# Splitting the expert weights into f16 high and low parts during attention: the work moved between engines, with a small reordering on VectorE

A Trainium2 kernel in raw Bass, reviewed for correctness before it was run.

## The reference

~~~python
import numpy as np
import jax
import jax.numpy as jnp
def _softmax(x, axis=-1):
    return jax.nn.softmax(x, axis=axis)
def _gelu(x):
    return jax.nn.gelu(x, approximate=True)
def _silu(x):
    return jax.nn.silu(x)
def _sigmoid(x):
    return jax.nn.sigmoid(x)
def _layernorm(x, axis=-1, eps=1e-05):
    m = jnp.mean(x, axis=axis, keepdims=True)
    v = jnp.var(x, axis=axis, keepdims=True)
    return (x - m) / jnp.sqrt(v + eps)
def _scatter_add(tgt, idx, src, axis=0):
    return tgt.at[idx].add(src)
def _segment_sum(src, seg, n):
    return jax.ops.segment_sum(src, seg, n)
kernel_name = 'mk_decoder_preln_d1_seqx_r4_0f9587'
def setup_inputs(seed: int=0):
    np.random.seed(seed)
    _w = jnp.asarray
    def _rec_inputs():
        import jax
        import jax.numpy as jnp
        _rk = jax.random.key(seed)
        x = 0.5 + 0.2887 * jax.random.normal(jax.random.fold_in(_rk, 1), (4, 512, 512), jnp.float32)
        _lenS = 512 - jax.random.randint(jax.random.fold_in(_rk, 7), (4,), 0, max(1, 512 // 4) + 1, jnp.int32)
        _lenS2 = 512 - jax.random.randint(jax.random.fold_in(_rk, 8), (4,), 0, max(1, 512 // 4) + 1, jnp.int32)
        _ctx_512P = jax.random.normal(jax.random.fold_in(_rk, 11), (4, 16, 128), jnp.float32)
        _ctx_512c = jax.random.dirichlet(jax.random.fold_in(_rk, 511), 0.3 * jnp.ones((16,), jnp.float32), (4, 512))
        _ctx_512t = jnp.einsum('bsk,bkd->bsd', _ctx_512c, _ctx_512P)
        _ctx_512t = _ctx_512t * jax.lax.rsqrt(jnp.mean(jnp.square(_ctx_512t)) + 1e-12) * 0.953939
        ctx_512 = 7.22013e-05 + 1.00017 * (_ctx_512t + 0.3 * jax.random.normal(jax.random.fold_in(_rk, 611), (4, 512, 128), jnp.float32))
        return (x, ctx_512)
    x, ctx_512 = _rec_inputs()
    def _L0_attn_setup():
        import jax, jax.numpy as jnp
        import numpy as np
        D_MODEL = 512
        N_HEADS = 16
        N_KV_HEADS = 4
        D_K = D_MODEL // N_HEADS
        KV_REP = N_HEADS // N_KV_HEADS
        def _rotate_half(u):
            u1, u2 = jnp.split(u, 2, axis=-1)
            return jnp.concatenate([-u2, u1], axis=-1)
        def _rope(q, k):
            T, d = (q.shape[2], q.shape[3])
            half = d // 2
            inv_freq = 1.0 / 10000.0 ** (jnp.arange(half, dtype=jnp.float32) / half)
            ang = jnp.arange(T, dtype=jnp.float32)[:, None] * inv_freq[None, :]
            cos = jnp.tile(jnp.cos(ang), (1, 2))[None, None]
            sin = jnp.tile(jnp.sin(ang), (1, 2))[None, None]
            q = q * cos + _rotate_half(q) * sin
            k = k * cos + _rotate_half(k) * sin
            return (q, k)
        key = jax.random.key(seed)
        ks = jax.random.split(key, 9)
        B, T = (4, 512)
        s = 0.02
        return {'x': jax.random.normal(ks[0], (B, T, D_MODEL), jnp.float32), 'wq_w': jax.random.normal(ks[1], (D_MODEL, N_HEADS * D_K), jnp.float32) * s, 'wq_b': jnp.zeros((N_HEADS * D_K,), jnp.float32), 'wk_w': jax.random.normal(ks[2], (D_MODEL, N_KV_HEADS * D_K), jnp.float32) * s, 'wk_b': jnp.zeros((N_KV_HEADS * D_K,), jnp.float32), 'wv_w': jax.random.normal(ks[3], (D_MODEL, N_KV_HEADS * D_K), jnp.float32) * s, 'wv_b': jnp.zeros((N_KV_HEADS * D_K,), jnp.float32), 'o_w': jax.random.normal(ks[4], (D_MODEL, D_MODEL), jnp.float32) * s, 'o_b': jnp.zeros((D_MODEL,), jnp.float32)}
    _L0_attn_all = _L0_attn_setup()
    _L0_attn_in = {k: v for k, v in _L0_attn_all.items() if k in ('wq_w', 'wq_b', 'wk_w', 'wk_b', 'wv_w', 'wv_b', 'o_w', 'o_b')}
    del _L0_attn_all
    def _L0_xattn_setup():
        import jax, jax.numpy as jnp
        import numpy as np
        P_ASEM = 0.6
        key = jax.random.key(seed)
        k1, k2, k3 = jax.random.split(key, 3)
        B, N, D = (8, 512, 128)
        x = jax.random.normal(k1, (B, N, D), dtype=jnp.float32)
        adj = jax.random.uniform(k2, (B, N, N), dtype=jnp.float32)
        bound = 1.0 / np.sqrt(2 * D)
        W = jax.random.uniform(k3, (1, 2 * D), dtype=jnp.float32, minval=-bound, maxval=bound)
        b = jnp.zeros((1,), dtype=jnp.float32)
        return {'x': x, 'adj': adj, 'W': W, 'b': b}
    _L0_xattn_all = _L0_xattn_setup()
    _L0_xattn_in = {k: v for k, v in _L0_xattn_all.items() if k in ('W', 'b')}
    del _L0_xattn_all
    def _L0_ffn_setup():
        import jax, jax.numpy as jnp
        import numpy as np
        from jax import lax
        TOP_K = 2
        N_EXPERTS = 8
        key = jax.random.key(seed)
        ks = jax.random.split(key, 7)
        B, S, H, I, E = (4, 512, 512, 352, N_EXPERTS)
        s_h = 1.0 / np.sqrt(H)
        s_i = 1.0 / np.sqrt(I)
        return {'hidden_states': jax.random.normal(ks[0], (B, S, H), jnp.float32), 'gate_w': jax.random.normal(ks[1], (E, H), jnp.float32) * s_h, 'w1': jax.random.normal(ks[2], (E, H, 2 * I), jnp.float32) * s_h, 'w2': jax.random.normal(ks[3], (E, I, H), jnp.float32) * s_i, 'sw1': jax.random.normal(ks[4], (I, H), jnp.float32) * s_h, 'sw2': jax.random.normal(ks[5], (I, H), jnp.float32) * s_h, 'sw3': jax.random.normal(ks[6], (H, I), jnp.float32) * s_i}
    _L0_ffn_all = _L0_ffn_setup()
    _L0_ffn_in = {k: v for k, v in _L0_ffn_all.items() if k in ('gate_w', 'w1', 'w2', 'sw1', 'sw2', 'sw3')}
    del _L0_ffn_all
    return {'x': x, 'ctx_512': ctx_512, 'L0_attn_wq_w': _L0_attn_in['wq_w'], 'L0_attn_wq_b': _L0_attn_in['wq_b'], 'L0_attn_wk_w': _L0_attn_in['wk_w'], 'L0_attn_wk_b': _L0_attn_in['wk_b'], 'L0_attn_wv_w': _L0_attn_in['wv_w'], 'L0_attn_wv_b': _L0_attn_in['wv_b'], 'L0_attn_o_w': _L0_attn_in['o_w'], 'L0_attn_o_b': _L0_attn_in['o_b'], 'L0_xattn_W': _L0_xattn_in['W'], 'L0_xattn_b': _L0_xattn_in['b'], 'L0_ffn_gate_w': _L0_ffn_in['gate_w'], 'L0_ffn_w1': _L0_ffn_in['w1'], 'L0_ffn_w2': _L0_ffn_in['w2'], 'L0_ffn_sw1': _L0_ffn_in['sw1'], 'L0_ffn_sw2': _L0_ffn_in['sw2'], 'L0_ffn_sw3': _L0_ffn_in['sw3']}
def reference(x, ctx_512, L0_attn_wq_w, L0_attn_wq_b, L0_attn_wk_w, L0_attn_wk_b, L0_attn_wv_w, L0_attn_wv_b, L0_attn_o_w, L0_attn_o_b, L0_xattn_W, L0_xattn_b, L0_ffn_gate_w, L0_ffn_w1, L0_ffn_w2, L0_ffn_sw1, L0_ffn_sw2, L0_ffn_sw3):
    import jax
    import jax.numpy as jnp
    def _L0_attn_ref(x, wq_w, wq_b, wk_w, wk_b, wv_w, wv_b, o_w, o_b):
        import jax, jax.numpy as jnp
        import numpy as np
        D_MODEL = 512
        N_HEADS = 16
        N_KV_HEADS = 4
        D_K = D_MODEL // N_HEADS
        KV_REP = N_HEADS // N_KV_HEADS
        def _rotate_half(u):
            u1, u2 = jnp.split(u, 2, axis=-1)
            return jnp.concatenate([-u2, u1], axis=-1)
        def _rope(q, k):
            T, d = (q.shape[2], q.shape[3])
            half = d // 2
            inv_freq = 1.0 / 10000.0 ** (jnp.arange(half, dtype=jnp.float32) / half)
            ang = jnp.arange(T, dtype=jnp.float32)[:, None] * inv_freq[None, :]
            cos = jnp.tile(jnp.cos(ang), (1, 2))[None, None]
            sin = jnp.tile(jnp.sin(ang), (1, 2))[None, None]
            q = q * cos + _rotate_half(q) * sin
            k = k * cos + _rotate_half(k) * sin
            return (q, k)
        B, T, _ = x.shape
        Q = (x @ wq_w + wq_b).reshape(B, T, N_HEADS, D_K).transpose(0, 2, 1, 3)
        K = (x @ wk_w + wk_b).reshape(B, T, N_KV_HEADS, D_K).transpose(0, 2, 1, 3)
        V = (x @ wv_w + wv_b).reshape(B, T, N_KV_HEADS, D_K).transpose(0, 2, 1, 3)
        Q, K = _rope(Q, K)
        K = jnp.repeat(K, KV_REP, axis=1)
        V = jnp.repeat(V, KV_REP, axis=1)
        scores = jnp.einsum('bhtd,bhTd->bhtT', Q, K)
        causal = jnp.triu(jnp.ones((T, T), bool), k=1)
        scores = jnp.where(causal, -jnp.inf, scores)
        attn = jax.nn.softmax(scores / jnp.sqrt(jnp.float32(D_K)), axis=-1)
        out = jnp.einsum('bhtT,bhTd->bhtd', attn, V)
        out = out.transpose(0, 2, 1, 3).reshape(B, T, N_HEADS * D_K)
        return out @ o_w + o_b
    def _L0_xattn_ref(x, adj, W, b):
        import jax, jax.numpy as jnp
        import numpy as np
        P_ASEM = 0.6
        D = x.shape[-1]
        Wi = W[:, :D]
        Wj = W[:, D:]
        si = jnp.einsum('bnd,d->bn', x, Wi[0])
        sj = jnp.einsum('bnd,d->bn', x, Wj[0])
        xij = jax.nn.sigmoid(si[:, :, None] + sj[:, None, :] + b[0])
        return P_ASEM * xij + (1.0 - P_ASEM) * adj
    def _L0_ffn_ref(hidden_states, gate_w, w1, w2, sw1, sw2, sw3):
        import jax, jax.numpy as jnp
        import numpy as np
        from jax import lax
        TOP_K = 2
        N_EXPERTS = 8
        B, S, H = hidden_states.shape
        x = hidden_states.reshape(-1, H)
        T = x.shape[0]
        logits = jnp.einsum('th,eh->te', x.astype(jnp.float32), gate_w.astype(jnp.float32))
        scores = jax.nn.softmax(logits, axis=-1)
        topk_w, topk_idx = lax.top_k(scores, TOP_K)
        topk_w = topk_w / (topk_w.sum(-1, keepdims=True) + 1e-20)
        topk_w = topk_w.astype(hidden_states.dtype)
        cw = jnp.zeros((T, N_EXPERTS), hidden_states.dtype).at[jnp.arange(T)[:, None], topk_idx].add(topk_w)
        def body(acc, ew):
            w1e, w2e, cwe = ew
            h = x @ w1e
            g, u = jnp.split(h, 2, axis=-1)
            y = jax.nn.silu(g) * u @ w2e
            return (acc + cwe[:, None] * y, None)
        moe, _ = lax.scan(body, jnp.zeros_like(x), (w1, w2, cw.T))
        moe = moe.reshape(B, S, H)
        shared = jnp.einsum('bsi,hi->bsh', jax.nn.silu(jnp.einsum('bsh,ih->bsi', hidden_states, sw1)) * jnp.einsum('bsh,ih->bsi', hidden_states, sw2), sw3)
        return moe + shared
    x = x + _L0_attn_ref(_layernorm(x, axis=-1), L0_attn_wq_w, L0_attn_wq_b, L0_attn_wk_w, L0_attn_wk_b, L0_attn_wv_w, L0_attn_wv_b, L0_attn_o_w, L0_attn_o_b)
    x = x + _L0_xattn_ref(ctx_512, _layernorm(x, axis=-1), L0_xattn_W, L0_xattn_b)
    x = x + _L0_ffn_ref(_layernorm(x, axis=-1), L0_ffn_gate_w, L0_ffn_w1, L0_ffn_w2, L0_ffn_sw1, L0_ffn_sw2, L0_ffn_sw3)
    return x
_drawn_inputs = setup_inputs
def setup_inputs(seed=0):
    import zlib
    import numpy as np
    out = dict(_drawn_inputs(seed))
    spreads = {'L0_attn_wq_b': (0.0, 0.59),
     'L0_attn_wk_b': (0.0, 0.8),
     'L0_attn_wv_b': (0.0, 0.1),
     'L0_attn_o_b': (0.0, 0.1)}
    factors = {}
    for name, (base, spread) in spreads.items():
        noise = np.random.default_rng([zlib.crc32(name.encode()), seed]).standard_normal(out[name].shape)
        drawn = base * np.exp(spread * noise) if base else spread * noise
        out[name] = jnp.asarray(drawn.astype(out[name].dtype))
    for name, factor in factors.items():
        out[name] = (out[name] * factor).astype(out[name].dtype)
    return out
~~~

## The kernel before

This version passed the check below.

Parts that the change does not touch are left out, as marked.

~~~python
from contextlib import ExitStack
import concourse.bass as bass
from concourse import mybir
F32 = mybir.dt.float32
F16 = mybir.dt.float16
BF16 = mybir.dt.bfloat16
I32 = mybir.dt.int32
U32 = mybir.dt.uint32
ALU = mybir.AluOpType
ACT = mybir.ActivationFunctionType
AX = mybir.AxisListType
B, T, D = 4, 512, 512
P = 128
NT = T // P
KC = D // P
HEADS, KVH, DK = 16, 4, 32
REP = HEADS // KVH
CTX = 128
NE, FF = 8, 352
TOK = B * T
TT = TOK // P
RT = (2 * TOK + NE * (P - 1)) // P
ST = TT // 2
FCH = [(0, 128), (128, 128), (256, 96)]
W1N = KC * 2 * FF
W2N = len(FCH) * D
WN = 2 * (W1N + W2N)
WSCALE = 256.0
EPS = 1e-5
MAGIC = 0x5F3759DF
NEWTON = 13
N_LN = 2 + NEWTON
N_ROPE = 4 * 5
N_AFTER = 2 * N_LN + 2 + NT
SLAB = 3
ARENA = 9552
NPAR = 8
PAIRS = KVH * NT * 2
CHUNK = [4, 0, 1, 2, 3]
PROJ_BANK = [6, 7, 6, 7, 6]
V_BANK = [7, 6]
GROUP_BANK = [4, 6, 4, 6]
OUT_BANK = [5, 7, 5, 7]
ROW_BANK = [0, 2, 6]
XT_BANK = [6, 7, 0, 1]
NQKV = D + 2 * P
# ... lines 47 to 50 left out
class Chain:
    def __init__(self, eng, sem, base=0):
        self.eng, self.sem, self.base, self.n = eng, sem, base, 0
    def link(self, ins, carrier=None):
        self.n += 1
        ins.then_inc(self.sem, 1)
# ... lines 57 to 60 left out
def decoder_kernel(nc, x, ctx, wq, wk, wv, bqk, bv, wo, bo, wi, wj, b_x, gate, w1, w2, cosT, sinT,
# ... lines 62 to 65 left out
    SC = float(DK) ** -0.5
    with ExitStack() as stack:
        def sb(name, shape, dt):
            return stack.enter_context(nc.sbuf_tensor(name, shape, dt))
        def sem(name):
            return stack.enter_context(nc.semaphore(name))
        W = sb("W", [P, (NE + 1) * WN], F16)
# ... lines 73 to 117 left out
        V = take("w", NT * P).rearrange("p (t d) -> p t d", t=NT)
# ... lines 119 to 136 left out
        ps = stack.enter_context(nc.psum_tensor("ps", [P, 8, 512], F32))
# ... lines 138 to 168 left out
        m_ok = sem("m_ok")
        mt_ps = sem("mt_ps")
        nmhi_ok = sem("nmhi_ok")
        nmlo_ok = sem("nmlo_ok")
        p_ok = sem("p_ok")
        mask_ok = sem("mask_ok")
        pv_ok = sem("pv_ok")
        oT_ok = sem("oT_ok")
        oTp_ok = sem("oTp_ok")
        wo_in = sem("wo_in")
        wo_hi_ok = sem("wo_hi_ok")
        wo_ok = sem("wo_ok")
        xrb_ok = sem("xrb_ok")
        op_ps = sem("op_ps")
        x2_ok = sem("x2_ok")
        x3_ok = sem("x3_ok")
        h3_ok = sem("h3_ok")
        whi_ok = sem("whi_ok")
        wlo_ok = sem("wlo_ok")
        row_in = [sem(f"row_in{i}") for i in range(B)]
        wqkv_hi_ok = sem("wqkv_hi_ok")
        rc_ok = sem("rc_ok")
        ch_ln = sem("ch_ln")
        ch_rope = sem("ch_rope")
        vc_ok = sem("vc_ok")
        ch_op = sem("ch_op")
        b_in = [sem(f"b_in{i}") for i in range(2)]
        x3_in = [sem(f"x3_in{i}") for i in range(2)]
        y_out = [sem(f"y_out{i}") for i in range(2)]
        bt_ps = sem("bt_ps")
        bhi_ok = sem("bhi_ok")
        blo_ok = sem("blo_ok")
        up_ps = sem("up_ps")
        silu_ok = sem("silu_ok")
        act_ok = sem("act_ok")
        at_ps = sem("at_ps")
        ahi_ok = sem("ahi_ok")
        alo_ok = sem("alo_ok")
        dn_ps = sem("dn_ps")
        y_ok = sem("y_ok")
        lg_ps = sem("lg_ps")
        lg_ok = sem("lg_ok")
# ... lines 211 to 258 left out
        LG = lsr[:, 0:TT * NE].rearrange("p (t e) -> p t e", t=TT)
        sidx = lsr[:, TT * NE:2 * TT * NE].bitcast(U32).rearrange("p (t e) -> p t e", t=TT)
        R = lsr[:, 2 * TT * NE:].rearrange("p (t e) -> p t e", t=TT)
        cmt = lsr[:, 0:RT * NE].rearrange("p (i e) -> p i e", i=RT)
        EX = takeb(TT * NE).rearrange("p (t e) -> p t e", t=TT)
# ... lines 264 to 284 left out
        def static(v):
            return isinstance(v, int)
        def w_cols(off, o, n, rows_=P):
            return W[0:rows_, off + o:off + o + n] if static(off) else W[0:rows_, bass.ds(off + o, n)]
        def dram_rows(t_, base, n=P):
# ... lines 290 to 301 left out
        def batches(eng, stage_fn):
# ... lines 303 to 306 left out
            stage_fn(B - 1)
        def has(b, ahead):
            return not static(b) or 0 <= b + ahead < B
        first_rows = -(-(WN // 2) // D)
# ... lines 311 to 316 left out
        def _(sp):
# ... lines 318 to 324 left out
            def load_stacks(b):
                sp.wait_ge(pair_ok, 2 * PAIRS * b)
                sp.wait_ge(rope_ok, 5 * b + 1)
                for c in range(KVH):
                    k_hi, k_lo = qk_hi[32 * c:32 * c + 32, 4, :], qk_lo[32 * c:32 * c + 32, 4, :]
                    for at, src in ((0, k_hi), (32, k_hi), (64, k_lo)):
                        sp.dma_start(Kst[at:at + 32, c, :], src).then_inc(kst_in, 16)
                sp.wait_ge(rope_ok, 5 * b + 5)
                for r in range(REP):
                    q_hi, q_lo = qk_hi[32 * r:32 * r + 32, 0:4, :], qk_lo[32 * r:32 * r + 32, 0:4, :]
                    for at, src in ((0, q_hi), (32, q_lo), (64, q_hi)):
                        sp.dma_start(Qst[at:at + 32, r:HEADS:REP, :], src).then_inc(qst_in, 16)
            def load_negmax(b):
                sp.wait_ge(nmhi_ok, b + 1)
# ... lines 339 to 353 left out
            for lo, n, src in ((0, D, wq), (D, P, wk), (D + P, P, wv)):
                sp.dma_start(wstage[:, :, lo:lo + n], src.rearrange("(k p) n -> p k n", p=P)).then_inc(wqkv_in, 16)
            for dst, src in ((bqk_sb[:, 0:5], bqk), (cos_sb, cosT), (sin_sb, sinT), (bv_sb, bv), (wj_sb, wj),
                             (wi_sb[:, 0:1], wi), (bx_sb[:, 0:1], b_x), (bo_sb, bo)):
                sp.dma_start(dst, src).then_inc(par_in, 16)
            sp.dma_start(wo_stage, wo.rearrange("(k p) n -> p k n", p=P)).then_inc(wo_in, 16)
            load_ctx(0)
# ... lines 361 to 363 left out
            with sp.Fori(0, RT) as i:
                sp.dma_start(disp[bass.ds(i * P, P), :], zero).then_inc(zeroed, 16)
            def batch(b):
                load_negmax(b)
# ... lines 368 to 391 left out
            def tiles(base, n, mode):
# ... lines 393 to 395 left out
                dst, dst0 = {"shared": (xsd, 0), "routed": (yd, 0), "final": (out_rows, first * P)}[mode]
                def load(i, slot, src=src, src0=src0):
                    if not (static(i) and i + fb < 2):
                        sp.wait_ge(bt_ps, i + (base - 1))
                    sp.dma_start(bx[:, slot, :], dram_rows(src, i * P + src0)).then_inc(b_in[slot], 16)
                def step(i, k, h):
                    if not static(i) or i + 2 < n:
# ... lines 403 to 405 left out
                    if not static(i) or i >= 2:
                        sp.wait_ge(y_ok, i + (fb - 1))
                        sp.dma_start(dram_rows(dst, i * P + (dst0 - 2 * P)), yb[:, k, :]).then_inc(y_out[k], 16)
                        if mode == "final":
                            sp.wait_ge(fin_ok, i - 1)
# ... lines 411 to 417 left out
                    if mode == "shared":
                        for u in units_at[i]:
                            load_half(2 + u)
                def load_half(u):
                    if u < 2 * (NE + 1 - SLAB):
                        sp.wait_ge(wlo_ok, 2 * SLAB + u - 1)
                        s, half = SLAB + u // 2, u % 2
                        o, _, cols, r = halves[half]
                        sp.dma_start(stage[:, o:o + cols].rearrange("p (k n) -> p k n", n=r),
                                     (w1, w2)[half][s].rearrange("(k p) n -> p k n", p=P)).then_inc(stage_sp[half], 16)
                if mode != "final":
                    for i in range(2):
# ... lines 430 to 444 left out
        def _(pool):
# ... lines 446 to 453 left out
                               pattern=[[-1, P]], channel_multiplier=1).then_inc(consts_ok, 1)
            pool.wait_ge(consts_ok, 3)
            pool.tensor_copy(identb, ident[:, :]).then_inc(consts_ok, 1)
            def rope_cos(b):
                for k in range(5):
                    pool.wait_ge(qb_ok, 5 * b + k + 1)
                    pool.wait_ge(rope_ok, 5 * b + max(0, k - 1))
                    pool.tensor_tensor(t1[:, k % 2, :], qb[:, k % 2, :], cos_sb, ALU.mult).then_inc(t1_ok, 1)
            def add_bias(b):
                pool.wait_ge(xr_in, 16 * b + 16)
                for t in range(NT):
                    pool.tensor_tensor(xr[:, t, :], xr[:, t, :], bo_sb, ALU.add).then_inc(xrb_ok, 1)
            def select(b):
                for u in range(PAIRS):
                    wait_apart(pool, p_ok, PAIRS * b + u + 1, pool_waits)
                    blk = pT[:, u % 4, :, 0:P]
                    pool.affine_select(out=blk, in_=blk, compare_op=ALU.is_ge, fill=0.0, base=0,
                                       pattern=[[0, 2], [1, P]], channel_multiplier=-1).then_inc(mask_ok, 1)
            def load_expert(s):
                for h in range(2):
                    if not (static(s) and s == 0):
                        pool.wait_ge(wlo_ok, s * 2 + (h - 1))
                    src = (w1, w2)[h]
                    src = src[s:s + 1] if static(s) else src[bass.ds(s, 1)]
                    o, _, n, r = halves[h]
                    pool.dma_start(stage[:, o:o + n].rearrange("p (k n) -> p k n", n=r),
                                   src.rearrange("o (k p) n -> p (o k) n", p=P)).then_inc(stage_in[h], 16)
            pool.wait_ge(par_in, 16 * NPAR)
            rope_cos(0)
            pool.wait_ge(wqkv_ok, 1)
            pool.wait_ge(qst_in, 16 * 3 * REP)
            load_expert(0)
            def batch(b):
                if has(b, 1):
                    rope_cos(b + 1)
                select(b)
                add_bias(b)
                if has(b, 1):
                    load_expert(b + 1)
            batches(pool, batch)
            pool.wait_ge(st_out, 16 * 2 * NT * B)
            pool.memset(lt_b, 1.0).then_inc(pz, 1)
            pool.memset(on_b, 1.0).then_inc(bconst, 1)
            pool.wait_ge(pz, 3)
            pool.affine_select(out=lt_b, in_=lt_b, compare_op=ALU.is_gt, fill=0.0, base=0,
                               pattern=[[1, P]], channel_multiplier=-1).then_inc(bconst, 1)
            for dst, pattern in ((iota8, [[0, TT], [1, NE]]), (it128, [[0, NE], [P, 16]]), (itile, [[1, RT], [0, NE]])):
                pool.iota(dst, pattern=pattern, base=0, channel_multiplier=0,
                          allow_small_or_imprecise_dtypes=True).then_inc(bconst, 1)
            pool.wait_ge(zeroed, 16 * RT)
            pool.wait_ge(route_ok, 1)
            for t in range(TT):
                if t % NT == 0:
                    pool.wait_ge(row_in[t // NT], 16)
                for c in range(2):
                    pool.indirect_dma_start(disp[:, :], bass.IndirectOffsetOnAxis(ap=slot_i[:, c, t:t + 1], axis=0),
                                            rows16[:, t, :], None).then_inc(sc_out[int(t >= first_rows)], 16)
            for k in range(2):
                pool.wait_ge(y_out[k], 16 * ((ST + RT + 1 - k) // 2))
            pool.wait_ge(dn_ps, ST + RT)
            for t in range(ST):
                if t >= 2:
                    pool.wait_ge(fin_ok, t - 1)
                    pool.wait_ge(y_ok, ST + RT + t - 1)
                for c in range(2):
                    pool.indirect_dma_start(gd[:, t % 2, c, :], None, yd[:, :],
# ... lines 520 to 526 left out
        def _(a):
            def project(b):
                a.wait_ge(proj_ok, 7 * b)
                for t in range(NT):
                    a.wait_ge(xt_ok, NT * b + t + 1)
                    a.activation(xhi[:, :, t * P:(t + 1) * P],
                                 ps[:, XT_BANK[t], :].rearrange("p (k t) -> p k t", k=KC), ACT.Copy).then_inc(xhi_ok, 1)
                if static(b) and b == 0:
                    a.wait_ge(par_in, 16 * NPAR)
                for k in range(5):
                    a.wait_ge(proj_ok, 7 * b + k + 1)
                    a.wait_ge(rope_ok, 5 * b + max(0, k - 1))
                    a.activation(qb[:, k % 2, :], ps[:, PROJ_BANK[k], :], ACT.Identity,
                                 bias=bqk_sb[:, CHUNK[k]:CHUNK[k] + 1], scale=1.0 / WSCALE).then_inc(qb_ok, 1)
            def context(b):
                a.wait_ge(ctxT_ps, b + 1)
                a.activation(ctxT, ps[:, 4, :], ACT.Copy).then_inc(ctxT_ok, 1)
                a.wait_ge(sj_ps, b + 1)
                a.wait_ge(sib_ok, b + 1)
# ... lines 546 to 548 left out
                for t in range(NT):
                    a.activation(th[:, t, :], ps[:, 4, :], ACT.Tanh, bias=sib[:, t:t + 1], scale=0.5).then_inc(th_ok, 1)
            def negmax(b):
                a.wait_ge(mt_ps, b + 1)
                a.wait_ge(nm_in, 32 * b)
                a.activation(nm_hi[0:HEADS, :], ps[0:HEADS, 5, :], ACT.Copy, scale=-1.0).then_inc(nmhi_ok, 1)
            def exps(b):
                for u in range(PAIRS):
                    n = T - P * (u // 2 % NT)
                    a.wait_ge(pair_ok, PAIRS * (2 * b + 1) + u + 1) if static(b) else \
                        a.wait_ge(pair_ok, b * (2 * PAIRS) + (PAIRS + u + 1))
                    if not static(b) or PAIRS * b + u >= 4:
                        if static(b) or u >= 4:
                            a.wait_ge(pv_ok, PAIRS * b + (u - 3))
                        else:
                            a.wait_ge(pv_ok, PAIRS * b)
                    a.activation(pT[:, u % 4, :, 0:n], ps[:, 2 * (u % 2):2 * (u % 2) + 2, 0:n], ACT.Exp, scale=SC)\
                        .then_inc(p_ok, 1)
            def high_part(s, half):
                o, dst, n, _ = halves[half]
                if static(s) and s > SLAB:
                    a.wait_ge(stage_sp[half], (s - SLAB) * 16)
                    if s >= NE - 1:
                        a.wait_ge(sc_out[0], 32 * first_rows)
                    if s == NE:
                        a.wait_ge(sc_out[1], 32 * (TT - first_rows))
                else:
                    a.wait_ge(stage_in[half], s * 16 + 16)
                a.activation(w_cols(s * WN, dst, n), stage[:, o:o + n], ACT.Copy, scale=WSCALE).then_inc(whi_ok, 1)
            a.wait_ge(wqkv_in, 48)
            a.activation(wqkv_hi[:, :, 0:D], wstage[:, :, 0:D], ACT.Copy, scale=WSCALE)
            a.activation(wqkv_hi[:, :, D:NQKV], wstage[:, :, D:NQKV], ACT.Copy, scale=WSCALE).then_inc(wqkv_hi_ok, 1)
            project(0)
            def copy_values(b):
                a.wait_ge(v_ok, 2 * b + 2)
                a.wait_ge(pv_ok, PAIRS * b)
                a.activation(V, Vn, ACT.Copy).then_inc(vc_ok, 1)
            copy_values(0)
            a.wait_ge(wo_in, 16)
            a.activation(wo_hi, wo_stage, ACT.Copy, scale=WSCALE).then_inc(wo_hi_ok, 1)
            def batch(b):
                negmax(b)
                if has(b, 1):
                    project(b + 1)
                exps(b)
                context(b)
                if has(b, 1):
                    copy_values(b + 1)
                    for half in range(2):
                        high_part(b, half)
            batches(a, batch)
            def router():
                def step(i, k):
                    a.wait_ge(bt_ps, i + 1)
                    if not static(i) or i >= 2:
                        a.wait_ge(lg_ps, i - 1)
                    a.activation(bhi[:, k, :, :], ps[:, 6 * k, :].rearrange("p (k t) -> p k t", k=KC), ACT.Copy)\
                        .then_inc(bhi_ok, 1)
                step(0, 0)
                step(1, 1)
                with a.Fori(1, TT // 2) as j:
                    step(j * 2, 0)
                    step(j * 2 + 1, 1)
            def tiles(base, n, mode):
                fb = base - TT
                def hi_part(i, k):
                    a.wait_ge(bt_ps, i + (base + 1))
                    if static(i) and i + fb < 2:
                        a.wait_ge(lg_ps, TT)
                    else:
                        a.wait_ge(up_ps, i + (fb - 1))
                    a.activation(bhi[:, k, :, :], ps[:, 0, :].rearrange("p (k t) -> p k t", k=KC), ACT.Copy)\
                        .then_inc(bhi_ok, 1)
                def step(i, k, h):
# ... lines 623 to 636 left out
                    if mode == "routed" and (not static(i) or i >= 2):
                        a.wait_ge(dn_ps, i + (fb - 1))
                        a.wait_ge(y_out[k], h * 16 + (fb // 2 - 1) * 16)
                        a.activation(yb[:, k, :], ps[:, 6, :], ACT.Copy, scale=1.0 / WSCALE).then_inc(y_ok, 1)
                    if mode == "shared":
                        if i == 0:
# ... lines 643 to 654 left out
        def _(v):
            def newton(ch, mv_, nw_):
# ... lines 657 to 661 left out
                for _ in range(3):
                    ch.link(v.tensor_tensor(tmp, y, y, ALU.mult))
                    ch.link(v.tensor_tensor(tmp, tmp, half, ALU.mult))
                    ch.link(v.scalar_tensor_tensor(out=y, in0=tmp, scalar=1.5, in1=y, op0=ALU.add, op1=ALU.mult))
            def norm_stats(ch, src, st, mv_):
                for t in range(NT):
                    ins = v.bn_stats(st[:, t, :], src[:, t, :])
# ... lines 669 to 686 left out
            def low_parts_of_rows(b):
                for t in range(NT):
                    v.wait_ge(xhi_ok, NT * b + t + 1)
                    v.tensor_tensor(xlo[:, :, t * P:(t + 1) * P],
                                    ps[:, XT_BANK[t], :].rearrange("p (k t) -> p k t", k=KC),
                                    xhi[:, :, t * P:(t + 1) * P], ALU.subtract).then_inc(xlo_ok, 1)
            def rotate(b):
                ch = Chain(v, ch_rope, b * N_ROPE)
                wait_apart(v, vc_ok, b, v_waits)
                v.wait_ge(kst_in, 16 * 3 * KVH * b)
                v.wait_ge(qst_in, 16 * 3 * REP * b)
                for k in range(6):
# ... lines 699 to 701 left out
                    if k >= 1:
                        c = CHUNK[k - 1]
                        v.tensor_tensor(qk_lo[:, c, :], rot, qk_hi[:, c, :], ALU.subtract).then_inc(rope_ok, 1)
                    if k < 5:
                        ch.link(exchange)
# ... lines 707 to 713 left out
            def values(b):
                for half in range(2):
                    v.wait_ge(proj_ok, 7 * b + 6 + half)
                    for i in range(2):
                        ins = v.scalar_tensor_tensor(out=Vn[:, 2 * half + i, :],
                                                     in0=ps[:, V_BANK[half], i * P:(i + 1) * P], scalar=1.0 / WSCALE,
                                                     in1=bv_sb, op0=ALU.mult, op1=ALU.add)
                    ins.then_inc(v_ok, 1)
            def maxima(b):
                for u in range(PAIRS):
                    t, hp = u // (HEADS // 2), u % (HEADS // 2)
                    v.wait_ge(pair_ok, b * (2 * PAIRS) + (u + 1))
                    if u == 0:
                        v.wait_ge(mt_ps, b)
                    bank = ROW_BANK[u % 3]
                    v.tensor_reduce(m[:, t, 2 * hp:2 * hp + 2], ps[:, bank:bank + 2, 0:P * (t + 1)],
                                    AX.X, ALU.max).then_inc(m_ok, 1)
                v.wait_ge(nmhi_ok, b + 1)
                v.scalar_tensor_tensor(out=nm_lo[0:HEADS, :], in0=ps[0:HEADS, 5, :], scalar=-1.0,
                                       in1=nm_hi[0:HEADS, :], op0=ALU.mult, op1=ALU.subtract).then_inc(nmlo_ok, 1)
            def normalise(b, c):
                v.wait_ge(pv_ok, PAIRS * b + (8 * c + 8))
                v.wait_ge(oTp_ok, KVH * b + c)
                rc0 = 2 * c + 1
                v.reciprocal(recip, ps[:, GROUP_BANK[c] + 1, :]).then_inc(rc_ok, 1)
                v.wait_ge(rc_ok, b * (2 * KVH) + rc0)
                v.tensor_tensor(recip, ps[:, GROUP_BANK[c], :], recip, ALU.mult).then_inc(oT_ok, 1)
                v.wait_ge(oT_ok, KVH * b + (c + 1))
                v.tensor_copy(oT_hi[:, c, :], recip).then_inc(rc_ok, 1)
                v.wait_ge(rc_ok, b * (2 * KVH) + (rc0 + 1))
                v.tensor_tensor(oT_lo[:, c, :], recip, oT_hi[:, c, :], ALU.subtract).then_inc(oTp_ok, 1)
            def context(b):
                v.wait_ge(si_ps, b + 1)
                v.wait_ge(th_ok, NT * b)
                v.tensor_scalar(sib, ps[:, 5, 0:NT], bx_sb[:, 0:1], 0.5, ALU.add, ALU.mult).then_inc(sib_ok, 1)
            def add_output(b, t):
                v.wait_ge(op_ps, NT * b + (t + 1))
                v.wait_ge(xrb_ok, NT * b + (t + 1))
                v.scalar_tensor_tensor(out=xr[:, t, :], in0=ps[:, OUT_BANK[t], :], scalar=1.0 / WSCALE,
                                       in1=xr[:, t, :], op0=ALU.mult, op1=ALU.add).then_inc(x2_ok, 1)
            def after_chain(b):
                return Chain(v, ch_op, b * N_AFTER)
            def x2_stats(b, ch):
                v.wait_ge(x2_ok, NT * b + NT)
                norm_stats(ch, xr, stats2, mv2)
                newton(ch, mv2, nw2)
                ch.link(v.tensor_tensor(lnB, mv2[:, :, 0], nw2[:, 3, :], ALU.mult))
                v.tensor_scalar(lnA, nw2[:, 3, :], 0.4, 1.0, ALU.mult, ALU.add)
# ... lines 762 to 774 left out
            def form_h3(b, ch):
# ... lines 776 to 780 left out
                assert ch.n == N_AFTER, ch.n
            def low_part(s, half):
                o, dst, n, _ = halves[half]
                v.wait_ge(whi_ok, s * 2 + (half + 1))
                v.scalar_tensor_tensor(out=w_cols(s * WN, dst + n, n), in0=stage[:, o:o + n], scalar=WSCALE,
                                       in1=w_cols(s * WN, dst, n), op0=ALU.mult, op1=ALU.subtract).then_inc(wlo_ok, 1)
            v.memset(Kst[96:98, :, :], 1.0).then_inc(kones_ok, 1)
            norm_x(0)
            low_parts_of_rows(0)
            v.wait_ge(wqkv_hi_ok, 1)
            v.scalar_tensor_tensor(out=wqkv_lo.rearrange("p k n -> p (k n)"), in0=stage[:, 0:KC * NQKV], scalar=WSCALE,
                                   in1=wqkv_hi.rearrange("p k n -> p (k n)"), op0=ALU.mult,
                                   op1=ALU.subtract).then_inc(wqkv_ok, 1)
            v.wait_ge(par_in, 16 * NPAR)
            rotate(0)
            values(0)
            norm_x(1)
            v.wait_ge(wo_hi_ok, 1)
            v.scalar_tensor_tensor(out=wo_lo, in0=wo_stage, scalar=WSCALE, in1=wo_hi, op0=ALU.mult,
                                   op1=ALU.subtract).then_inc(wo_ok, 1)
            def batch(b):
                maxima(b)
                if has(b, 1):
                    low_parts_of_rows(b + 1)
                    rotate(b + 1)
                    values(b + 1)
                ch = after_chain(b - 1) if has(b, -1) else None
                if ch:
                    x2_stats(b - 1, ch)
                normalise(b, 0)
                if ch:
                    form_x3(b - 1, ch)
                normalise(b, 1)
                normalise(b, 2)
                if ch:
                    x3_stats(b - 1, ch)
                normalise(b, 3)
                context(b)
                if ch:
                    form_h3(b - 1, ch)
                add_output(b, 0)
                if has(b, 1):
                    low_part(b, 0)
                if has(b, 2):
                    xch = x_chain(b + 2)
                    x_stats(b + 2, xch)
                add_output(b, 1)
                if has(b, 2):
                    newton(xch, mv, nw)
                if has(b, 1):
                    low_part(b, 1)
                add_output(b, 2)
                if has(b, 2):
                    x_divide()
                add_output(b, 3)
            batches(v, batch)
            rch = Chain(v, r_dve)
            v.wait_ge(g_in, 16)
            rch.link(v.tensor_scalar(g_f, g_f, WSCALE, None, ALU.mult))
            v.memset(ps[96:P, 5, 2 * P:3 * P], 0.0).then_inc(g_ok, 1)
            rch.link(v.tensor_copy(g_hi, g_f))
            v.tensor_tensor(g_lo, g_f, g_hi, ALU.subtract).then_inc(g_ok, 1)
            def route_tiles(first, last):
                def lo_part(i, k):
                    v.wait_ge(bhi_ok, i + 1)
                    v.tensor_tensor(blo[:, k, :, :], ps[:, 6 * k, :].rearrange("p (k t) -> p k t", k=KC), bhi[:, k, :, :],
                                    ALU.subtract).then_inc(blo_ok, 1)
                def take_logits(i, k):
                    v.wait_ge(lg_ps, i + 1)
                    v.tensor_scalar(LG[:, i, :], ps[:, 7 - 2 * k, 0:NE], 1.0 / WSCALE, None, ALU.mult).then_inc(lg_ok, 1)
                for i in range(first, last):
                    lo_part(i, i % 2)
# ... lines 853 to 865 left out
            def best_two():
# ... lines 867 to 873 left out
                rch.link(ins)
                v.tensor_tensor(EX, srt, srt[:, :, 0:1].to_broadcast([P, TT, NE]), ALU.subtract).then_inc(diff_ok, 1)
                for c in range(2):
                    rch.link(v.tensor_copy(idx_f[:, c, :], sidx[:, :, c]))
# ... lines 878 to 894 left out
            def place_pairs():
                rch.link(v.tensor_tensor(cmt, itile, nte[:, 2:3, :].to_broadcast([P, RT, NE]), ALU.is_ge))
                rch.link(v.tensor_reduce(toff_f[:, 0:RT], cmt, AX.X, ALU.add))
                rch.link(v.tensor_scalar(toff_f[:, 0:RT], toff_f[:, 0:RT], float(NE - 1), float(WN), ALU.min, ALU.mult))
                v.tensor_scalar(toff[:, 0:RT], toff_f[:, 0:RT], float(WN), None, ALU.add).then_inc(table_ok, 1)
                rch.link(v.tensor_tensor(nte[:, 3, :], nte[:, 2, :], nte[:, 1, :], ALU.subtract))
                rch.link(v.tensor_scalar(nte[:, 3, :], nte[:, 3, :], float(P), None, ALU.mult))
# ... lines 902 to 918 left out
            def tiles(base, n, mode):
                fb = base - TT
                def lo_part(i, k):
                    v.wait_ge(bhi_ok, i + (base + 1))
                    v.tensor_tensor(blo[:, k, :, :], ps[:, 0, :].rearrange("p (k t) -> p k t", k=KC), bhi[:, k, :, :],
                                    ALU.subtract).then_inc(blo_ok, 1)
                def add_rows(acc, rows, t, k):
                    nonlocal added
# ... lines 927 to 935 left out
                def step(i, k, h):
# ... lines 937 to 944 left out
                    if not static(i) or 1 <= i <= n:
                        v.wait_ge(ahi_ok, i + fb)
                        v.tensor_tensor(alo[:, 1 - k, :, :], ps[:, 5, 0:3 * P].rearrange("p (k t) -> p k t", k=3),
                                        ahi[:, 1 - k, :, :], ALU.subtract).then_inc(alo_ok, 1)
                    if mode == "final" and i >= 2:
                        s, seen = i % 2, i // 2
# ... lines 951 to 961 left out
                    if mode != "routed" and i >= 2:
                        s, seen = i % 2, i // 2
                        v.wait_ge(dn_ps, i + (fb - 1))
                        v.wait_ge(x3_in[s], 16 * seen + (16 * (ST // 2) if mode == "final" else 0))
                        if i + fb >= 4:
                            v.wait_ge(y_out[k], 16 * ((i - 2 + fb) // 2))
                        v.scalar_tensor_tensor(out=yb[:, k, :], in0=ps[:, 6, :], scalar=1.0 / WSCALE, in1=x3b[:, s, :],
                                               op0=ALU.mult, op1=ALU.add).then_inc(y_ok, 1)
                    if mode == "shared":
                        if i == 0:
# ... lines 972 to 986 left out
        def _(pe):
            def project(b):
# ... lines 989 to 1014 left out
                for half in range(2):
                    pe.wait_ge(qb_ok, 5 * b + (4 + half))
                    for i in range(2):
                        t, n = 2 * half + i, 0
# ... lines 1019 to 1024 left out
            def context(b):
                pe.wait_ge(ctx_ld, 16 * b + 16)
                pe.wait_ge(oT_ok, KVH * b + 3)
                for t in range(NT):
                    ins = pe.transpose(ps[:, 4, t * P:(t + 1) * P], ctx_sb[:, t, :], ident[:, :])
# ... lines 1030 to 1035 left out
            def row_scores(b):
                pe.wait_ge(kst_in, 16 * 3 * KVH * b + 16 * 3 * KVH)
                pe.wait_ge(qst_in, 16 * 3 * REP * b + 16 * 3 * REP)
                for u in range(PAIRS):
# ... lines 1040 to 1060 left out
            def attend(b):
                LAG = 2
                def products(u):
# ... lines 1064 to 1066 left out
                    if u % 8 == 0:
# ... lines 1068 to 1074 left out
                        else:
                            pe.wait_ge(oT_ok, KVH * b + (c - 1))
                    for bank, left in ((GROUP_BANK[c], V[:, j, c * DK:(c + 1) * DK]), (GROUP_BANK[c] + 1, ones32)):
                        for i in range(2):
# ... lines 1079 to 1096 left out
            def output(b):
                pe.wait_ge(oTp_ok, KVH * b + KVH)
                pe.wait_ge(sib_ok, b + 1)
                if static(b) and b == 0:
# ... lines 1101 to 1152 left out
            def tiles(base, n, mode):
                fb = base - TT
                def transpose_rows(i, k, h):
                    pe.wait_ge(b_in[k], 16 * ((i + fb) // 2 + 1) if static(i) else h * 16 + (fb // 2 + 1) * 16)
                    pe.wait_ge(blo_ok, i + base)
                    for c in range(KC):
                        ins = pe.transpose(ps[:, 0, c * P:(c + 1) * P], bx[:, k, c * P:(c + 1) * P], ident[:, :])
                    ins.then_inc(bt_ps, 1)
                def expert_of(i):
                    if mode != "routed":
                        return 0
                    at = toff[0:1, i:i + 1] if static(i) else toff[0:1, bass.ds(i, 1)]
                    return pe.value_load(at, min_val=WN, max_val=NE * WN)
                def up(i, k):
                    off = expert_of(i)
                    pe.wait_ge(blo_ok, i + (base + 1))
                    if not static(i) or i + fb >= 2:
                        pe.wait_ge(act_ok, i + (fb - 1))
                    n = 0
                    for left, part in ((bhi, 0), (bhi, 1), (blo, 0)):
                        for c in range(KC):
                            for g in range(2):
                                ins = pe.matmul(ps[:, 1 + 2 * k + g, 0:FF], left[:, k, c, :],
                                                w_cols(off, part * W1N + c * 2 * FF + g * FF, FF),
                                                start=(n == 0), stop=(n == 3 * KC - 1))
                            n += 1
                    ins.then_inc(up_ps, 1)
                def down(i, k):
                    off = expert_of(i)
                    pe.wait_ge(alo_ok, i + (fb + 1))
                    pe.wait_ge(y_ok, i + fb) if not static(i) or i + fb >= 1 else None
                    n = 0
                    for left, part in ((ahi, 0), (ahi, 1), (alo, 0)):
                        for c, (_, r) in enumerate(FCH):
                            ins = pe.matmul(ps[:, 6, :], left[0:r, k, c, :],
                                            w_cols(off, 2 * W1N + part * W2N + c * D, D, r), start=(n == 0), stop=(n == 8))
                            n += 1
                    ins.then_inc(dn_ps, 1)
                def step(i, k, h):
                    if not static(i) or i < n:
                        up(i, k)
                    if not static(i) or i + 1 < n:
                        transpose_rows(i + 1, 1 - k, h + i % 2 if static(i) else h + k)
                    if not static(i) or 1 <= i <= n:
                        pe.wait_ge(act_ok, i + fb)
                        if not static(i) or i + fb >= 2:
                            pe.wait_ge(alo_ok, i + (fb - 1))
                        for c, (o, r) in enumerate(FCH):
                            ins = pe.transpose(ps[0:r, 5, c * P:(c + 1) * P], act[:, 1 - k, o:o + r], ident[:, :])
                        ins.then_inc(at_ps, 1)
                    if not static(i) or i >= 2:
                        down(i - 2, k)
                transpose_rows(0, base % 2, 0)
# ... lines 1206 to 1213 left out
            router()
            pe.wait_ge(wlo_ok, 2)
            tiles(TT, ST, "shared")
            pe.wait_ge(wlo_ok, 2 * (NE + 1))
            pe.wait_ge(table_ok, 1)
            pe.wait_ge(route_ok, 1)
            tiles(TT + ST, RT, "routed")
            tiles(TT + ST + RT, ST, "final")
def rope_tables():
# ... lines 1223 to 1227 left out
    return (np.ascontiguousarray(np.tile(np.concatenate([cos, cos]), (P // DK, 1))),
            np.ascontiguousarray(np.tile(np.concatenate([-sin, sin]), (P // DK, 1))))
def kernel(**inputs):
# ... lines 1231 to 1251 left out
    for name, a in ins.items():
        a = np.ascontiguousarray(a)
        arrays["in_" + name] = a
        aps[name] = nc.dram_tensor("in_" + name, a.shape, mb.dt.float32, kind="ExternalInput").ap()
    aps["out"] = nc.dram_tensor("out_0", (B, T, D), mb.dt.float32, kind="ExternalOutput").ap()
    for name, n in (("h3d", TOK), ("xsd", TOK), ("x3d", TOK), ("disp", RT * P), ("yd", RT * P)):
        aps[name] = nc.dram_tensor(name, (n, D), mb.dt.float32).ap()
# ... lines 1259 to 1262 left out
~~~

## The change

While attention runs, VectorE no longer forms the low halves of the first three expert weight slabs. ScalarE makes the high half, then scales the f32 staging buffer in place by 256. GpSimd subtracts the high half to get the low half and, once that subtraction is done, loads the next slab into the same staging half. VectorE is relieved of six long instructions, the LayerNorm statistics of x3 move one head group earlier, and three wait expressions are written more plainly.

~~~diff
--- before.py
+++ after.py
@@ -183,8 +183,9 @@
         x2_ok = sem("x2_ok")
         x3_ok = sem("x3_ok")
         h3_ok = sem("h3_ok")
         whi_ok = sem("whi_ok")
+        wst_ok = sem("wst_ok")
         wlo_ok = sem("wlo_ok")
         row_in = [sem(f"row_in{i}") for i in range(B)]
         wqkv_hi_ok = sem("wqkv_hi_ok")
         rc_ok = sem("rc_ok")
@@ -468,29 +469,34 @@
                     wait_apart(pool, p_ok, PAIRS * b + u + 1, pool_waits)
                     blk = pT[:, u % 4, :, 0:P]
                     pool.affine_select(out=blk, in_=blk, compare_op=ALU.is_ge, fill=0.0, base=0,
                                        pattern=[[0, 2], [1, P]], channel_multiplier=-1).then_inc(mask_ok, 1)
-            def load_expert(s):
-                for h in range(2):
-                    if not (static(s) and s == 0):
-                        pool.wait_ge(wlo_ok, s * 2 + (h - 1))
-                    src = (w1, w2)[h]
-                    src = src[s:s + 1] if static(s) else src[bass.ds(s, 1)]
-                    o, _, n, r = halves[h]
-                    pool.dma_start(stage[:, o:o + n].rearrange("p (k n) -> p k n", n=r),
-                                   src.rearrange("o (k p) n -> p (o k) n", p=P)).then_inc(stage_in[h], 16)
+            def load_half(s, h):
+                src = (w1, w2)[h]
+                src = src[s:s + 1] if static(s) else src[bass.ds(s, 1)]
+                o, _, n, r = halves[h]
+                pool.dma_start(stage[:, o:o + n].rearrange("p (k n) -> p k n", n=r),
+                               src.rearrange("o (k p) n -> p (o k) n", p=P)).then_inc(stage_in[h], 16)
+            def low_parts(s):
+                for h, (o, dst, n, _) in enumerate(halves):
+                    pool.wait_ge(wst_ok, s * 2 + (h + 1))
+                    pool.tensor_tensor(w_cols(s * WN, dst + n, n), stage[:, o:o + n], w_cols(s * WN, dst, n),
+                                       ALU.subtract).then_inc(wlo_ok, 1)
+                    pool.wait_ge(wlo_ok, s * 2 + (h + 1))
+                    load_half(s + 1, h)
             pool.wait_ge(par_in, 16 * NPAR)
             rope_cos(0)
             pool.wait_ge(wqkv_ok, 1)
             pool.wait_ge(qst_in, 16 * 3 * REP)
-            load_expert(0)
+            for h in range(2):
+                load_half(0, h)
             def batch(b):
                 if has(b, 1):
                     rope_cos(b + 1)
                 select(b)
                 add_bias(b)
                 if has(b, 1):
-                    load_expert(b + 1)
+                    low_parts(b)
             batches(pool, batch)
             pool.wait_ge(st_out, 16 * 2 * NT * B)
             pool.memset(lt_b, 1.0).then_inc(pz, 1)
             pool.memset(on_b, 1.0).then_inc(bconst, 1)
@@ -574,8 +580,12 @@
                         a.wait_ge(sc_out[1], 32 * (TT - first_rows))
                 else:
                     a.wait_ge(stage_in[half], s * 16 + 16)
                 a.activation(w_cols(s * WN, dst, n), stage[:, o:o + n], ACT.Copy, scale=WSCALE).then_inc(whi_ok, 1)
+            def scale_stage(s, half):
+                st = stage[:, halves[half][0]:halves[half][0] + halves[half][2]]
+                a.wait_ge(whi_ok, s * 2 + (half + 1))
+                a.activation(st, st, ACT.Copy, scale=WSCALE).then_inc(wst_ok, 1)
             a.wait_ge(wqkv_in, 48)
             a.activation(wqkv_hi[:, :, 0:D], wstage[:, :, 0:D], ACT.Copy, scale=WSCALE)
             a.activation(wqkv_hi[:, :, D:NQKV], wstage[:, :, D:NQKV], ACT.Copy, scale=WSCALE).then_inc(wqkv_hi_ok, 1)
             project(0)
@@ -595,8 +605,9 @@
                 if has(b, 1):
                     copy_values(b + 1)
                     for half in range(2):
                         high_part(b, half)
+                        scale_stage(b, half)
             batches(a, batch)
             def router():
                 def step(i, k):
                     a.wait_ge(bt_ps, i + 1)
@@ -733,15 +744,14 @@
                                        in1=nm_hi[0:HEADS, :], op0=ALU.mult, op1=ALU.subtract).then_inc(nmlo_ok, 1)
             def normalise(b, c):
                 v.wait_ge(pv_ok, PAIRS * b + (8 * c + 8))
                 v.wait_ge(oTp_ok, KVH * b + c)
-                rc0 = 2 * c + 1
                 v.reciprocal(recip, ps[:, GROUP_BANK[c] + 1, :]).then_inc(rc_ok, 1)
-                v.wait_ge(rc_ok, b * (2 * KVH) + rc0)
+                v.wait_ge(rc_ok, b * (2 * KVH) + (2 * c + 1))
                 v.tensor_tensor(recip, ps[:, GROUP_BANK[c], :], recip, ALU.mult).then_inc(oT_ok, 1)
                 v.wait_ge(oT_ok, KVH * b + (c + 1))
                 v.tensor_copy(oT_hi[:, c, :], recip).then_inc(rc_ok, 1)
-                v.wait_ge(rc_ok, b * (2 * KVH) + (rc0 + 1))
+                v.wait_ge(rc_ok, b * (2 * KVH) + (2 * c + 2))
                 v.tensor_tensor(oT_lo[:, c, :], recip, oT_hi[:, c, :], ALU.subtract).then_inc(oTp_ok, 1)
             def context(b):
                 v.wait_ge(si_ps, b + 1)
                 v.wait_ge(th_ok, NT * b)
@@ -810,26 +820,22 @@
                 normalise(b, 0)
                 if ch:
                     form_x3(b - 1, ch)
                 normalise(b, 1)
-                normalise(b, 2)
                 if ch:
                     x3_stats(b - 1, ch)
+                normalise(b, 2)
                 normalise(b, 3)
                 context(b)
                 if ch:
                     form_h3(b - 1, ch)
                 add_output(b, 0)
-                if has(b, 1):
-                    low_part(b, 0)
                 if has(b, 2):
                     xch = x_chain(b + 2)
                     x_stats(b + 2, xch)
                 add_output(b, 1)
                 if has(b, 2):
                     newton(xch, mv, nw)
-                if has(b, 1):
-                    low_part(b, 1)
                 add_output(b, 2)
                 if has(b, 2):
                     x_divide()
                 add_output(b, 3)
@@ -1179,9 +1185,9 @@
                     ins.then_inc(up_ps, 1)
                 def down(i, k):
                     off = expert_of(i)
                     pe.wait_ge(alo_ok, i + (fb + 1))
-                    pe.wait_ge(y_ok, i + fb) if not static(i) or i + fb >= 1 else None
+                    pe.wait_ge(y_ok, i + fb)
                     n = 0
                     for left, part in ((ahi, 0), (ahi, 1), (alo, 0)):
                         for c, (_, r) in enumerate(FCH):
                             ins = pe.matmul(ps[:, 6, :], left[0:r, k, c, :],
~~~

## The check

The check is the build for the chip, then a run in the instruction-level simulator with its race detector on. The run must end, and the outputs must be finite and agree with the reference within bounds. The ways it can end:

A. it passes
B. a data race: two accesses to the same memory (SBUF, PSUM or DRAM) that nothing orders, a PSUM bank conflict among them
C. a semaphore race: a wait that different increments can meet, or an increment or clear that is not ordered with a wait and can change what the wait sees
D. deadlock or hang: instructions wait on each other for ever, whether the build finds the cycle, the simulator stops, or the run times out
E. NaN or inf turns up in an output or on the way
F. wrong values: finite, but they differ from the reference by more than the check allows
G. a read of memory that was never written or still holds another tile's data, or an access out of bounds
H. the build refuses the kernel: no space, an operand or instruction that the hardware rules do not allow, or a check of the builder such as low-precision accumulation
I. the chip stops the program with an error

## The review, before the run

**`stage`.** For each half the writers and readers run as follows.
- The GpSimd DMA writes it, and ScalarE waits `stage_in[half], s * 16 + 16`.
- `high_part` reads it and increments `whi_ok` to 2s+half+1.
- `scale_stage` waits for exactly that value before overwriting the half in place, which closes the same-engine write-after-read.
- GpSimd waits `wst_ok, s * 2 + (h + 1)`, subtracts, then waits for its own `wlo_ok, s * 2 + (h + 1)` before `load_half(s + 1, h)` overwrites the half.

The first load still waits `wqkv_ok`, after the last reader of `wstage`. No other visible code touches `stage` in this phase.

**Counts.**
- ScalarE calls `scale_stage` for b = 0, 1, 2, so `wst_ok` ends at 6. GpSimd waits for 1 to 6.
- GpSimd raises `wlo_ok` to 6. VectorE's `low_part` continues from slab 3 to 18, matching `pe.wait_ge(wlo_ok, 2 * (NE + 1))`.
- GpSimd loads slabs 0 to 3, so each `stage_in` ends at 64, which `high_part(3)` needs.
- Slab 3 is never scaled in place, and VectorE's `low_part(3)` still multiplies by `WSCALE`. No slab is scaled twice.

**`wlo_ok` now has two incrementing engines.** This place deserves the least trust. VectorE's seventh increment must not stand in for GpSimd's sixth. The direct chain through `stage_in[0]` orders it only after the fifth. However, GpSimd waits for `wlo_ok` 6 before the last `load_half`, and only then runs `select(3)`. VectorE cannot pass `normalise(3, ...)` without `pv_ok` from TensorE, which needs those masks. VectorE's `low_part(3, 0)` comes later in its program, so the seventh increment is ordered. SP's first wait on this semaphore in `load_half` is for 7.

**Ordering lost on VectorE.** The removed `low_part` waited on `whi_ok`, which also ordered VectorE after ScalarE's `context(b)` and `copy_values(b + 1)`.
- The next ScalarE wait is `nmhi_ok, b + 1` in the following `maxima`. ScalarE reaches that `negmax` only after the whole previous batch.
- `form_x3(b - 1)`, which would consume `th`, runs after that wait, so it is covered.
- The ops in between are `x_stats`, `newton`, `x_divide`, `add_output` and the max reductions. As visible, they touch x, `xr`, `m` and PSUM banks whose readiness comes from TensorE.
- TensorE's reuse of bank 4 after `th` is covered by the next batch's `p_ok`, which follows in ScalarE's order.

**Deadlock.** GpSimd's `low_parts(b)` needs ScalarE past `exps(b)`, `context(b)` and `copy_values(b + 1)`. These need `select(b)` and `rope_cos(b + 1)`, both earlier in the same GpSimd batch, and VectorE's `values(b + 1)` and `context(b)`. Nothing needs GpSimd's batch b+1. For half 1, `high_part(b, 1)` needs the load issued a batch earlier.

**Reordering of `x3_stats`.** It moves ahead of `normalise(b, 2)`. By its visible twin `x2_stats` it works on `stats2`, `mv2` and `nw2`, while `normalise` uses `recip` and `oT_*`. The number of chain links is unchanged. TensorE's `context(b)` waits `oT_ok, KVH * b + 3`, which still comes from `normalise(b, 2)`.

**Waits.** `pe.wait_ge(y_ok, i + fb)` becomes a wait for 0 on the first tile. The code already waits for 0 in `a.wait_ge(proj_ok, 7 * b)` at b = 0. Replacing `rc0` leaves the numbers unchanged.

**Operands.** GpSimd reads f32 and f16 and writes f16, all in SBUF, so the rule of the Trainium skill (PSUM — Partial Sum Buffer) that GpSimd cannot touch PSUM is kept. The regions `dst..dst+n` and `dst+n..dst+2n` are disjoint. `w_cols` on a GpSimd compute instruction is new in the visible code, but VectorE and ScalarE used the same `w_cols`.

**Numerics.** Multiplying by 256 is exact in f32. The subtraction has the same operands in the same order as before, so the low part is unchanged. Each half is fully written before it is read.

Chances: A 0.87, B 0.04, C 0.03, D 0.02, E 0.005, F 0.01, G 0.005, H 0.015, I 0.005.

Forecast: A.

## The result

The version passed the check.

## Which parts matter

Each of these was run through the same check:

- the change without its part at lines 578 to 599 (from `a.wait_ge(wqkv_in, 48)`) of the kernel before: deadlocked ("DeadlockException: Deadlock detected! / simulate(): machine quiescent with 42 timeline(s) still parked — deadlock: /   core 0 I-1331: parked on SemWait { wait: SyncWait { sync_type: semaphore, id: 124, ant_name: Some("rope_ok"), wait_mode: sem_ge_imm, wait_value: Some(11), wait_reg: None }, receive_overhead_ns: 8 }")
- the change without its part at lines 737 to 743 (from `rc0 = 2 * c + 1`) of the kernel before: passed the check

## Why

It holds because the work left VectorE without losing a link. Each half of `stage` still goes through one chain of semaphores, and each counter ends at the value its waiters expect.

**The new chain.** For slab s and half h the order is as follows.
- The GpSimd DMA fills the half, and `high_part` waits for it on `stage_in[half], s * 16 + 16`.
- `scale_stage` waits `whi_ok, s * 2 + (half + 1)` before it overwrites the half that `high_part` has just read.
- GpSimd waits `wst_ok, s * 2 + (h + 1)`, subtracts, and waits for its own `wlo_ok` before `load_half(s + 1, h)`.

ScalarE calls `scale_stage` for b = 0, 1 and 2, so `wst_ok` reaches 6, which is GpSimd's last wait.

**The run without the ScalarE part.** Without lines 578 to 599 of the change, nothing raises `wst_ok`, and the kernel deadlocks.
- In GpSimd's order, `batch(0)` runs `rope_cos(1)`, `select(0)`, `add_bias(0)` and then `low_parts(0)`, which waits for `wst_ok` 1. The `rope_cos(2)` of `batch(1)` lies behind that wait.
- On VectorE, the eleventh `rope_ok` comes from `rotate(2)`, after five from each of `rotate(0)` and `rotate(1)`. It needs the cosine products of `rope_cos(2)`. The lines with its wait are left out, but in the printed code `t1_ok` is raised only in `rope_cos`.
- The message names `rope_ok` with value 11, which is 5·2 + 1. ScalarE's `project(2)` waits for it at k = 2. SP's `load_stacks(2)` has the same value, but behind a wait for `pair_ok` 128. That count includes all of batch 1's pairs, and ScalarE's `exps(1)` comes after `project(2)`. Of these two, ScalarE is therefore the likelier waiter, though the message does not name the engine and the left-out lines may hold other waits on `rope_ok`.

So the printed wait is two engines away from the cause. The run shows that `scale_stage` is needed for progress. It does not test the numbers.

**Two engines raise `wlo_ok`.** GpSimd gives counts 1 to 6 and VectorE those from 7 on. GpSimd waits for 6 inside `low_parts(2)`, before `select(3)`. ScalarE's `exps(3)` and VectorE's `normalise(3, ...)` need products that use those masks, and `low_part(3, 0)` comes after both. An increment of 7 therefore cannot be taken for 6.

**Reload of the half.** Without `pool.wait_ge(wlo_ok, s * 2 + (h + 1))`, the DMA could overwrite the half while the subtraction reads it (not run).

**Numbers.** Multiplying by 256 is a power-of-two scaling, so the in-place f32 value is exact. The old form computed stage·256 − high in one instruction. The new one computes the same difference from the scaled half. Had VectorE's `low_part` been left in for slabs 0 to 2, it could have scaled an already scaled half, since it waits for `whi_ok` and not for `wst_ok`, and it would have raised `wlo_ok` too often (not run).

**Rewritten waits.** The run without the `rc0` part passed, as the equal values 2c + 1 and 2c + 2 predict. That part decides nothing.

**Not settled.** The `x3_stats` move, the plain `y_ok` wait and the removal of `low_part` were not run alone. They are shown to work only together.

## On a chip

The pass says nothing about time. The Trainium skill (SBUF — State Buffer) says a VectorE instruction with two SBUF inputs contends with a GpSimd instruction that reads SBUF, and that the second to start blocks fully, so relieving VectorE may gain less than expected. No chip run is shown.

## The review in hindsight

The forecast was right. The deciding step was to follow `stage` through `stage_in`, `whi_ok`, `wst_ok` and `wlo_ok`, with `wst_ok` counted to 6 on both sides. The deadlock without the `scale_stage` part bears out that GpSimd's progress depends on those increments.

The `wlo_ok` argument was also well made. It noticed that the `stage_in[0]` chain alone orders VectorE's seventh increment only after the fifth, and found the stronger order through `select(3)`. It could have added that ScalarE's `exps(3)` gives the same order ahead of `high_part(3, 0)`. The reading of `rc0` as unchanged is confirmed by its own run.

The deadlock paragraph said what `low_parts(b)` needs, but did not name who stalls when it never returns. The run shows a parked wait on `rope_ok`, which the code traces to `rope_cos` in GpSimd's next batch. The forecast did not need that detail.

## What to carry to other kernels

When a step moves to another engine, rebuild the whole chain on its buffer: fill, each reader, in-place rewrite, last reader, refill, and count every semaphore to its last value. If two engines raise one semaphore, one after the other, and a wait counts only the first engine's increments, find what puts the last of these before the second engine's first. A missing increment can show up as a parked wait on an unrelated semaphore, as `wst_ok` did here on `rope_ok`, so trace back from the printed wait through each engine's program order.
